# A change to a kernel

A Trainium2 kernel in Tile. Each change is traced through the code before it is run; then its result is given, and at the end why.

## The inputs

From the reference program:

~~~python
kernel_name = 'mk_adaln_ffn_d1_seqx_r4_637a3e'
_drawn_inputs = setup_inputs
def setup_inputs(seed: int=0):
    np.random.seed(seed)
    _w = jnp.asarray
    def _rec_inputs():
        import jax
        import jax.numpy as jnp
        _rk = jax.random.key(seed)
        x = -0.000125 + 0.9999 * jax.random.normal(jax.random.fold_in(_rk, 1), (32, 64, 256), jnp.float32)
        _lenS = 64 - jax.random.randint(jax.random.fold_in(_rk, 7), (32,), 0, max(1, 64 // 4) + 1, jnp.int32)
        _lenS2 = 64 - jax.random.randint(jax.random.fold_in(_rk, 8), (32,), 0, max(1, 64 // 4) + 1, jnp.int32)
        cond_1024 = jax.random.uniform(jax.random.fold_in(_rk, 11), (32, 256), jnp.float32, 0.0, 0.999927)
        return (x, cond_1024)
    x, cond_1024 = _rec_inputs()
    def _L0_cond_setup():
        import jax, jax.numpy as jnp
        import numpy as np
        DT = 0.001
        key = jax.random.key(seed)
        k1, k2 = jax.random.split(key)
        inputs = jax.random.normal(k1, (16, 512, 256), dtype=jnp.float32)
        initial_state = jax.random.uniform(k2, (16, 256), dtype=jnp.float32)
        return {'inputs': inputs, 'initial_state': initial_state}
    _L0_cond_all = _L0_cond_setup()
    _L0_cond_in = {k: v for k, v in _L0_cond_all.items() if k in ()}
    del _L0_cond_all
    def _L0_ffn_setup():
        import jax, jax.numpy as jnp
        import numpy as np
        HID, FFN, E, K = (256, 1024, 8, 2)
        CAP_FACTOR = 1.25
        key = jax.random.key(seed)
        k1, k2, k3, k4 = jax.random.split(key, 4)
        B, T = (4, 512)
        x = jax.random.normal(k1, (B, T, HID), dtype=jnp.float32)
        router_w = jax.random.normal(k2, (E, HID), dtype=jnp.float32) * 0.02
        w1 = jax.random.normal(k3, (E, HID, FFN), dtype=jnp.float32) * 0.02
        w2 = jax.random.normal(k4, (E, FFN, HID), dtype=jnp.float32) * 0.02
        return {'x': x, 'router_w': router_w, 'w1': w1, 'w2': w2}
    _L0_ffn_all = _L0_ffn_setup()
    _L0_ffn_in = {k: v for k, v in _L0_ffn_all.items() if k in ('router_w', 'w1', 'w2')}
    del _L0_ffn_all
    return {'x': x, 'cond_1024': cond_1024, 'L0_ffn_router_w': _L0_ffn_in['router_w'], 'L0_ffn_w1': _L0_ffn_in['w1'], 'L0_ffn_w2': _L0_ffn_in['w2']}
def setup_inputs(seed=0):
    import zlib
    import numpy as np
    out = dict(_drawn_inputs(seed))
    spreads = {}
    factors = {}
    for name, (base, spread) in spreads.items():
        noise = np.random.default_rng([zlib.crc32(name.encode()), seed]).standard_normal(out[name].shape)
        drawn = base * np.exp(spread * noise) if base else spread * noise
        out[name] = jnp.asarray(drawn.astype(out[name].dtype))
    for name, factor in factors.items():
        out[name] = (out[name] * factor).astype(out[name].dtype)
    return out
~~~

## The kernel

This version passes the check below. Parts that the changes do not touch are left out, as marked.

~~~python
from contextlib import ExitStack
import concourse.bass as bass
# ... lines 3 to 10 stand in the diff
ALU = mybir.AluOpType
AX = mybir.AxisListType
PSUM = bass.MemoryType.PSUM
DT = 0.001
# ... lines 15 to 20 stand in the diff
    tc: tile.TileContext,
    x: bass.AP,
    cond: bass.AP,
    router_w: bass.AP,
    w1: bass.AP,
    w2: bass.AP,
    out: bass.AP,
):
    nc = tc.nc
# ... lines 30 to 87 stand in the diff
    iota_t = iota_f("iota_t", [P, NT], [[1, NT]])
# ... lines 89 to 98 stand in the diff
        ps_c = s1.enter_context(tc.tile_pool(name="ps_c", bufs=2, space=PSUM))
        ps_t = s1.enter_context(tc.tile_pool(name="ps_t", bufs=2, space=PSUM))
        ps_1 = s1.enter_context(tc.tile_pool(name="ps_1", bufs=1, space=PSUM))
        initT = big.tile([P, HC, B], F32, name="initT")
# ... lines 103 to 109 stand in the diff
            nc.vector.tensor_copy(rwT[:, c, :], tp[:, :E])
        lg_ps = ps_1.tile([P, NB, E], F32, name="lg_ps")
        for g in range(NG):
            rates = work.tile([P, GB, H], F32, name="rates")
            nc.vector.tensor_scalar(
                rates, x_sb[:, g * GB : (g + 1) * GB, :], 0.0, DT, ALU.max, ALU.mult
            )
            spk = work.tile([P, HC, GB * P], F32, name="spk")
            for c in range(HC):
                cs = ps_c.tile([P, BG, T], F32, name="cs")
                csf = cs.rearrange("p b t -> p (b t)")
                for i in range(GB):
                    nc.tensor.matmul(
                        csf[:, i * P : (i + 1) * P],
                        rates[:, i, c * P : (c + 1) * P],
                        trib,
                        start=True,
                        stop=True,
                    )
                ini = initT[:, c, g * BG : (g + 1) * BG].unsqueeze(2)
                acc = work.tile([P, BG, T + 1], F32, name="acc")
                nc.vector.tensor_copy(acc[:, :, 0:1], ini)
                nc.vector.tensor_tensor(acc[:, :, 1:], cs, ini.to_broadcast([P, BG, T]), ALU.add)
                rnd = work.tile([P, BG, T + 1], I32, name="rnd")
                nc.vector.tensor_copy(rnd, acc)
                above = work.tile([P, BG, T + 1], F32, name="above")
                nc.vector.tensor_tensor(above, rnd, acc, ALU.is_gt)
                fl = acc
                nc.vector.tensor_tensor(fl, rnd, above, ALU.subtract)
                nc.vector.tensor_tensor(
                    spk[:, c, :].rearrange("p (b t) -> p b t", t=T),
                    fl[:, :, 1:],
                    fl[:, :, :T],
                    ALU.subtract,
                )
                nc.scalar.mul(spk[:, c, :], spk[:, c, :], INV_DT)
            spt = work.tile([P, GB, H], F32, name="spt")
            for i in range(GB):
                for c in range(HC):
                    nc.tensor.matmul(
                        lg_ps[:, g * GB + i, :],
                        spk[:, c, i * P : (i + 1) * P],
                        rwT[:, c, :],
                        start=(c == 0),
                        stop=(c == HC - 1),
                    )
                tp = ps_t.tile([P, 512], F32, tag="tp", name=f"tps{g}_{i}")
                for c in range(HC):
                    nc.tensor.transpose(
                        tp[:, c * P : (c + 1) * P], spk[:, c, i * P : (i + 1) * P], ident
                    )
                nc.scalar.copy(spt[:, i, :], tp[:, :H])
            nc.scalar.dma_start(
                spk_dram[g * GB * P : (g + 1) * GB * P, :].rearrange("(i p) h -> p i h", p=P), spt
            )
        def bc(ap, n):
            return ap.unsqueeze(2).to_broadcast([P, ap.shape[1], n])
        pr = big.tile([P, NB, E], F32, name="pr")
        red = big.tile([P, NB], F32, name="red")
        nc.vector.tensor_reduce(red, lg_ps, AX.X, ALU.max)
        nc.vector.tensor_tensor(pr, lg_ps, bc(red, E), ALU.subtract)
        nc.scalar.activation(pr, pr, AF.Exp)
        nc.vector.tensor_reduce(red, pr, AX.X, ALU.add)
        nc.vector.reciprocal(red, red)
        nc.vector.tensor_tensor(pr, pr, bc(red, E), ALU.mult)
        prf = pr.rearrange("p b e -> p (b e)")
        nc.vector.scalar_tensor_tensor(prf, prf, TINY, prf, ALU.is_ge, ALU.mult)
        oh = big.tile([P, K, NB, E], F32, name="oh")
        top = big.tile([P, K, NB], F32, name="top")
        tmp = big.tile([P, NB, E], F32, name="tmp")
        rev_bc = rev_e.unsqueeze(1).to_broadcast([P, NB, E])
        for k in range(K):
            nc.vector.tensor_reduce(top[:, k, :], pr, AX.X, ALU.max)
            nc.vector.tensor_tensor(tmp, pr, bc(top[:, k, :], E), ALU.is_equal)
            nc.vector.tensor_tensor(tmp, tmp, rev_bc, ALU.mult)
            nc.vector.tensor_reduce(red, tmp, AX.X, ALU.max)
            nc.vector.tensor_tensor(oh[:, k], tmp, bc(red, E), ALU.is_equal)
            if k < K - 1:
                ohf = oh[:, k].rearrange("p b e -> p (b e)")
                nc.vector.scalar_tensor_tensor(prf, ohf, -2.0, prf, ALU.mult, ALU.add)
        nc.vector.tensor_tensor(red, top[:, 0, :], top[:, 1, :], ALU.add)
        nc.vector.reciprocal(red, red)
        nc.vector.tensor_tensor(top, top, red.unsqueeze(1).to_broadcast([P, K, NB]), ALU.mult)
        ohf = oh.rearrange("p k b e -> p (k b e)")
        cum_ps = ps_1.tile([P, K * NB * E], F32, name="cum_ps")
        nc.tensor.matmul(cum_ps, tri, ohf, start=True, stop=True)
        tot_ps = ps_1.tile([P, K, NB, E], F32, name="tot_ps")
        nc.tensor.matmul(
            tot_ps.rearrange("p k b e -> p (k b e)"), ones, ohf, start=True, stop=True
        )
        tot = big.tile([P, K, NB, E], F32, name="tot")
        nc.vector.tensor_copy(tot, tot_ps)
        sums = tot
        d = 1
        while d < NB:
            nxt = big.tile([P, K, NB, E], F32, name=f"sums{d}")
            for k in range(K):
                nc.vector.tensor_copy(nxt[:, k, :d], sums[:, k, :d])
                nc.vector.tensor_tensor(nxt[:, k, d:], sums[:, k, d:], sums[:, k, : NB - d], ALU.add)
            sums, d = nxt, 2 * d
        pos = big.tile([P, K, NB, E], F32, name="pos")
        posf = pos.rearrange("p k b e -> p (k b e)")
        nc.vector.tensor_tensor(posf, sums.rearrange("p k b e -> p (k b e)"), tot.rearrange("p k b e -> p (k b e)"), ALU.subtract)
        nc.vector.tensor_tensor(posf, cum_ps, posf, ALU.add)
        nc.vector.tensor_tensor(posf, posf, ohf, ALU.mult)
        place = big.tile([P, K * NB], F32, name="place")
        nc.vector.tensor_reduce(place, pos.rearrange("p k b e -> p (k b) e"), AX.X, ALU.add)
        keep = big.tile([P, K * NB], F32, name="keep")
        nc.vector.tensor_scalar(keep, place, float(CAP), None, ALU.is_le)
        nc.vector.tensor_tensor(
            gate.rearrange("p k b -> p (k b)"), top.rearrange("p k b -> p (k b)"), keep, ALU.mult
        )
        kept = big.tile([P, K, E], F32, name="kept")
        nc.vector.tensor_scalar(kept, sums[:, :, NB - 1, :], float(CAP), None, ALU.min)
        rows = big.tile([P, E], F32, name="rows")
        nc.vector.tensor_tensor(rows, kept[:, 0, :], kept[:, 1, :], ALU.add)
        over = big.tile([P, E, MAXT], F32, name="over")
        nc.vector.tensor_tensor(
            over, bc(rows, MAXT), iota_x.unsqueeze(1).to_broadcast([P, E, MAXT]), ALU.is_gt
        )
        ntile = big.tile([P, E], F32, name="ntile")
        nc.vector.tensor_reduce(ntile, over, AX.X, ALU.add)
# ... lines 232 to 238 left out
        base = big.tile([P, K, E], F32, name="base")
# ... lines 240 to 268 left out
        hit = big.tile([P, K * NB, NT], F32, name="hit")
# ... lines 270 to 273 left out
        for j in range(K * NB):
            i = j % NB
            sel = work.tile([P, P], F32, name="sel")
# ... lines 277 to 283 left out
    with ExitStack() as s2:
        xp = s2.enter_context(tc.tile_pool(name="xp", bufs=4))
        hp = s2.enter_context(tc.tile_pool(name="hp", bufs=2))
# ... lines 287 to 289 left out
        ps_ht = s2.enter_context(tc.tile_pool(name="ps_ht", bufs=2, space=PSUM))
        ps_y = s2.enter_context(tc.tile_pool(name="ps_y", bufs=2, space=PSUM))
        def first(t):
            xg = xp.tile([P, H], F32, name="xg")
            nc.gpsimd.indirect_dma_start(
                out=xg,
                out_offset=None,
                in_=spk_dram[:, :],
                in_offset=bass.IndirectOffsetOnAxis(ap=idx_u[:, t : t + 1], axis=0),
            )
            off = nc.values_load(
                off_i[0:1, t : t + 1],
                engines=[mybir.EngineType.PE],
                min_val=0,
                max_val=(E - 1) * WE,
                skip_runtime_bounds_check_because="the expert's index is clamped to E - 1",
# ... lines 306 to 324 left out
        def second(t, off, h):
            ht = hp.tile([P, FC, P], F32, name="ht")
            for f in range(FF // 512):
                ht_ps = ps_ht.tile([P, 4, P], F32, name="ht_ps")
                for j in range(4):
                    fc = 4 * f + j
                    nc.tensor.transpose(ht_ps[:, j, :], h[:, fc * P : (fc + 1) * P], ident)
                nc.vector.tensor_copy(ht[:, 4 * f : 4 * f + 4, :], ht_ps)
            y_ps = ps_y.tile([P, H], F32, name="y_ps")
            for fc in range(FC):
                nc.tensor.matmul(
                    y_ps,
                    ht[:, fc, :],
                    w2_sb[:, bass.ds(off + fc * H, H)],
                    start=(fc == 0),
                    stop=(fc == FC - 1),
                )
            y = yp.tile([P, H], F32, name="y")
            nc.scalar.copy(y, y_ps)
            nc.sync.dma_start(y_dram[t * P : (t + 1) * P, :], y)
# ... lines 345 to 351 left out
    with tc.tile_pool(name="op", bufs=4) as op:
        for i in range(NB):
            acc = x_sb[:, i, :]
            for k in range(K):
                yk = op.tile([P, H], F32, tag=f"yk{k}", name=f"yk{k}_{i}")
                nc.gpsimd.indirect_dma_start(
                    out=yk,
                    out_offset=None,
                    in_=y_dram[:, :],
                    in_offset=bass.IndirectOffsetOnAxis(ap=slot_u[:, k, i : i + 1], axis=0),
# ... lines 362 to 382 left out
    for i, (shape, dtype) in enumerate(_OUTS):
# ... lines 384 to 390 left out
~~~

## The check

Each version is built for the chip and then run in the instruction-level simulator with its race detector on. The run must end, and the outputs must be finite and agree with the reference within bounds. A version can fail by a data race, a semaphore race, a deadlock, NaN or inf, wrong values, a read of memory that it has not written, or a refusal by the build. The simulator fills memory that was never written with NaN and refuses most reads of bytes that still belong to an earlier tile. Tile gives a tile its slot at its first write; tiles of one tag take their slots in the order in which the code first writes them, while other ready work may be reordered; a deadlock over slots is found when the kernel is built. The race detector takes semaphore waits and drains, with what follows from them, as order. Queue order serves between TensorE's matmuls and transposes, except in the row-tile case below; on another engine it does not order a compute instruction's write after an earlier compute instruction's read, whatever the distance. It also counts as data races, when nothing orders them, two engines on one PSUM bank and 32-partition quadrant, reads included; two matmuls from different row tiles of one tiling mode into one bank and quadrant; and two Pool instructions in which different Q7 cores both read or both write the same 16 partitions, the cores being counted from each operand's start partition. A wait on an engine's compute instruction covers its earlier compute instructions. Most reads of SBUF or PSUM bytes last written under another tensor's name are refused, padding included.

## Change 1, to the kernel above

~~~diff
--- before.py
+++ after.py
@@ -3,8 +3,10 @@
 import concourse.tile as tile
 from concourse import mybir
 from concourse._compat import with_exitstack
+from concourse.ap import dram_disjoint_views
 from concourse.masks import make_identity, make_upper_triangular
 F32 = mybir.dt.float32
+BF16 = mybir.dt.bfloat16
 I32 = mybir.dt.int32
 U32 = mybir.dt.uint32
 AF = mybir.ActivationFunctionType
@@ -15,6 +17,8 @@
 INV_DT = 999.99995
 TINY = 2.0**-126
 CAP_FACTOR = 1.25
+def tiles_at_most(N, E, K):
+    return (K * N + E * 127) // 128
 @with_exitstack
 def adaln_ffn_kernel(
     ctx: ExitStack,
@@ -30,58 +34,716 @@
     P = 128
     B, T, H = x.shape
     E, _, FF = w1.shape
+    N = B * T
+    NB = N // P
+    HC = H // P
+    FC = FF // P
+    WE = HC * FF
+    assert WE == FC * H
+    of = out.rearrange("b t h -> (b t) h")
+    const = ctx.enter_context(tc.tile_pool(name="const", bufs=1))
+    wpool = ctx.enter_context(tc.tile_pool(name="weights", bufs=1))
+    dram = ctx.enter_context(tc.tile_pool(name="dram", bufs=1, space=bass.MemoryType.DRAM))
+    cond_sb = const.tile([B, H], F32, name="cond_sb")
+    nc.scalar.dma_start(cond_sb, cond)
+    x_sb = const.tile([P, NB, H], F32, name="x_sb")
+    xf = x.rearrange("b t h -> (b t) h").rearrange("(i p) h -> p i h", p=P)
+    for s in (slice(0, 2), slice(2, 4), slice(4, 6), slice(6, 8), slice(8, 12), slice(12, 16)):
+        nc.sync.dma_start(x_sb[:, s, :], xf[:, s, :])
+    rw_sb = const.tile([E, H], F32, name="rw_sb")
+    nc.scalar.dma_start(rw_sb, router_w)
+    w2_sb = wpool.tile([P, E * WE], F32, name="w2_sb")
+    for e in range(E):
+        nc.sync.dma_start(
+            w2_sb[:, e * WE : (e + 1) * WE].rearrange("p (c h) -> p c h", c=FC),
+            w2[e].rearrange("(c p) h -> p c h", p=P),
+        )
+    for s in (slice(0, 8), slice(8, 16)):
+        nc.sync.dma_start(of.rearrange("(i p) h -> p i h", p=P)[:, s, :], x_sb[:, s, :])
+    spk_dram = dram.tile([N, H], F32, name="spk_dram")
+    y_dram = dram.tile([tiles_at_most(N, E, 2) * P, H], F32, name="y_dram")
+    shape = (B, T, H, E, FF)
+    bad_i = const.tile([P, 1], I32, name="bad_i")
+    sparse(tc, x.rearrange("b t h -> (b t) h"), x_sb, cond_sb, rw_sb, w1.rearrange("e h f -> (e h) f"), w2_sb, out, bad_i, shape)
+    bad = nc.values_load(
+        bad_i[0:1, 0:1],
+        min_val=0,
+        max_val=16 * P,
+        skip_runtime_bounds_check_because="it is a count of flags, at most 16 in a partition",
+    )
+    with tc.If(bad > 0):
+        general(tc, x_sb, cond_sb, rw_sb, w1, w2_sb, out, spk_dram, y_dram, shape)
+SB = 32
+RE = 32
+@with_exitstack
+def sparse(ctx, tc, xf, x_sb, cond_sb, rw_sb, w1r, w2_sb, out, bad_i, shape):
+    nc = tc.nc
+    P = 128
+    B, T, H, E, FF = shape
     K = 2
     N = B * T
     NB = N // P
     HC = H // P
     FC = FF // P
     WE = HC * FF
-    assert WE == FC * H
     CAP = max(1, int(CAP_FACTOR * N / E * K))
-    NT = (K * N + E * (P - 1)) // P
+    JT = NB * SB // P
+    BT = NB // JT
+    W = 2
+    JW = JT // W
+    BW = NB // W
+    D = P // RE
+    Q = E // D
+    FAR = 4096.0
+    assert E * H <= FAR
+    FEW = 2.0**100
+    sc = ctx.enter_context(tc.tile_pool(name="sc", bufs=1))
+    warm = sc.tile([P, 4], F32, name="warm")
+    nc.vector.memset(warm, 0.0)
+    nc.scalar.activation(warm, warm, AF.Sqrt)
+    zero = sc.tile([P, 1], F32, name="zero")
+    nc.vector.memset(zero, 0.0)
+    busy = sc.tile([P, 512], BF16, name="busy")
+    nc.vector.memset(busy, 0.0)
+    selc = sc.tile([3 * B, B], BF16, name="selc")
+    selt = sc.tile([3 * B, B, T], BF16, name="selt")
+    nc.gpsimd.memset(selc, 0.0)
+    def diagonal(ap, base, value):
+        nc.gpsimd.affine_select(
+            out=ap,
+            in_=ap,
+            compare_op=ALU.not_equal,
+            fill=value,
+            base=base,
+            pattern=[[-1, ap.shape[1]]],
+            channel_multiplier=1,
+        )
+    def iota(out, pattern, base=0, channel_multiplier=0):
+        nc.gpsimd.iota(
+            out,
+            pattern=pattern,
+            base=base,
+            channel_multiplier=channel_multiplier,
+            allow_small_or_imprecise_dtypes=True,
+        )
+    for c in range(3):
+        diagonal(selc[c * B : (c + 1) * B, :], 0, 1.0)
+    trib = sc.tile([P, P], F32, name="trib")
+    make_upper_triangular(nc, trib)
+    for j in range(P // T - 1):
+        nc.gpsimd.memset(trib[j * T : (j + 1) * T, (j + 1) * T :], 0.0)
+    for q in range(4):
+        s = slice(q * B // 4, (q + 1) * B // 4)
+        spread = nc.vector.tensor_copy(selt[:, s, :], selc[:, s].unsqueeze(2).to_broadcast([3 * B, B // 4, T]))
+    ident = sc.tile([P, P], F32, name="ident")
+    make_identity(nc, ident)
+    cols = sc.tile([P, HC, 4], BF16, name="cols")
+    hid = sc.tile([P, HC], I32, name="hid")
+    nc.gpsimd.iota(hid, pattern=[[P, HC]], base=0, channel_multiplier=1)
+    nc.gpsimd.memset(cols[:, :, 0], -FEW)
+    nc.gpsimd.tensor_copy(cols[:, :, 1], hid)
+    hsq = sc.tile([P, HC], I32, name="hsq")
+    nc.gpsimd.tensor_tensor(hsq, hid, hid, ALU.mult)
+    blk = sc.tile([P, JT], F32, name="blk")
+    blk_i = sc.tile([P, JT], I32, name="blk_i")
+    nc.gpsimd.iota(blk_i, pattern=[[0, JT]], base=0, channel_multiplier=1)
+    blk_j = sc.tile([P, JT], F32, name="blk_j")
+    iota(blk_j, [[BT, JT]])
+    dm = sc.tile([P, P], BF16, name="dm")
+    dmt = sc.tile([P, P], BF16, name="dmt")
+    nc.gpsimd.memset(dm, 0.0)
+    nc.gpsimd.memset(dmt, 0.0)
+    for j in range(P // T):
+        s = slice(j * T, (j + 1) * T)
+        diagonal(dm[s, s], 0, 1.0)
+        diagonal(dm[s, s], 1, -1.0)
+        diagonal(dmt[s, s], 0, 1.0)
+        diagonal(dmt[s, s], -1, -1.0)
+    tri = sc.tile([P, P], BF16, name="tri")
+    make_upper_triangular(nc, tri)
+    iota_s = sc.tile([P, SB, BT], BF16, name="iota_s")
+    iota(iota_s, [[1, SB], [0, BT]], base=1)
+    turn_r = sc.tile([P, SB, BT], F32, name="turn_r")
+    iota(turn_r, [[1, SB], [SB, BT]])
+    place = sc.tile([P, 1], BF16, name="place")
+    iota(place, [[1, 1]], channel_multiplier=1)
+    ones = sc.tile([P, P], BF16, name="ones")
+    nc.gpsimd.memset(ones, 1.0)
+    iota_r = sc.tile([P, RE, JW], BF16, name="iota_r")
+    iota(iota_r, [[1, RE], [0, JW]], base=1)
+    w1_row = sc.tile([P, Q, 2], F32, name="w1_row")
+    for d in range(D):
+        iota(w1_row[d * RE : (d + 1) * RE], [[D * H, Q], [int(FAR), 2]], base=d * H)
+    info = sc.tile([P, JT, 4], BF16, name="info")
+    nc.gpsimd.memset(info[:, :, 2], 1.0)
+    iota_p = sc.tile([P, P], BF16, name="iota_p")
+    iota(iota_p, [[1, P]], base=1)
+    iota_o = sc.tile([P, P], F32, name="iota_o")
+    iota(iota_o, [[1, P]], base=1)
+    own = sc.tile([P, D], F32, name="own")
+    nc.gpsimd.memset(own, 0.0)
+    for d in range(D):
+        nc.gpsimd.memset(own[d * RE : (d + 1) * RE, d : d + 1], 1.0)
+    what = sc.tile([P, JT, 3], BF16, name="what")
+    nc.gpsimd.memset(what[:, :, 2], 1.0)
+    xlim = sc.tile([P, 1], F32, name="xlim")
+    nc.gpsimd.memset(xlim, -0.9 / (T * DT))
+    flag = sc.tile([P, 10], BF16, name="flag")
+    nc.gpsimd.memset(flag, 0.0)
+    srank = sc.tile([P, 1], I32, name="srank")
+    turn = sc.tile([P, 1], F32, name="turn")
+    trs = sc.tile([P, P], BF16, name="trs")
+    tok1 = sc.tile([P, JT], F32, name="tok1")
+    def rest_of_constants():
+        nc.vector.tensor_scalar(hid, hsq, 8, 9, ALU.logical_shift_right, ALU.logical_shift_left)
+        nc.vector.tensor_copy(cols[:, :, 2], hid)
+        nc.vector.tensor_scalar(hid, hsq, 255, 1, ALU.bitwise_and, ALU.logical_shift_left)
+        nc.vector.tensor_copy(cols[:, :, 3], hid)
+        nc.vector.tensor_scalar(srank, blk_i[:, 0:1], BT.bit_length() - 1, None, ALU.logical_shift_right)
+        nc.vector.tensor_scalar(blk_i, blk_i, BT - 1, None, ALU.bitwise_and)
+        nc.vector.tensor_tensor(blk, blk_i, blk_j, ALU.add)
+        nc.vector.tensor_copy(turn, srank)
+        nc.vector.scalar_tensor_tensor(turn, blk[:, 0:1], float(SB), turn, ALU.mult, ALU.add)
+        nc.vector.tensor_scalar(trs, turn_r.rearrange("p s q -> p (s q)"), turn, None, ALU.is_ge)
+        nc.vector.tensor_scalar(tok1, blk, float(P), 1.0, ALU.mult, ALU.add)
+    gp = ctx.enter_context(tc.tile_pool(name="gp", bufs=1))
+    w1g = gp.tile([P, W, Q, 2, FF], F32, name="w1g")
+    def clear(w, q):
+        return nc.scalar.copy(w1g[:, w, q, 1, :], zero[:, 0:1].to_broadcast([P, FF]))
+    def pieces(out3, of, tmp):
+        nc.vector.tensor_copy(out3[0], of)
+        nc.vector.tensor_tensor(tmp, of, out3[0], ALU.subtract)
+        nc.vector.tensor_copy(out3[1], tmp)
+        nc.vector.tensor_tensor(tmp, tmp, out3[1], ALU.subtract)
+        return nc.vector.tensor_copy(out3[2], tmp)
+    def bc(ap, n):
+        return ap.unsqueeze(2).to_broadcast([P, ap.shape[1], n])
+    big = ctx.enter_context(tc.tile_pool(name="big", bufs=1))
+    work = ctx.enter_context(tc.tile_pool(name="work", bufs=6))
+    fw = ctx.enter_context(tc.tile_pool(name="fw", bufs=2))
+    psum = ctx.enter_context(tc.tile_pool(name="psum", bufs=1, space=PSUM))
+    wide = [psum.tile([P, 512], F32, name=f"wide{i}") for i in range(4)]
+    mid = [psum.tile([P, 512], F32, name=f"mid{i}") for i in range(2)]
+    small = [psum.tile([P, 512], F32, name=f"small{w}") for w in range(W)]
+    used = [0] * W
+    def few(w, cols):
+        used[w] += cols
+        return small[w][:, used[w] - cols : used[w]]
+    spun = [0]
+    def spin(n):
+        for _ in range(n):
+            spun[0] += 1
+            last = nc.tensor.matmul(mid[spun[0] % 2], busy[:, :P], busy, start=True, stop=True)
+        return last
+    spin(8)
+    con = big.tile([3 * B, H], BF16, name="con")
+    ctmp = big.tile([B, H], F32, name="ctmp")
+    with tc.issue_after(spread.ins):
+        pieces([con[c * B : (c + 1) * B, :] for c in range(3)], cond_sb, ctmp)
+    ge = big.tile([P, NB, H], BF16, name="ge")
+    sums = big.tile([P, NB], BF16, name="sums")
+    nb = P // T
+    def states(gs):
+        for g in gs:
+            rel = work.tile([P, 2, H], F32, name="rel")
+            made = nc.scalar.activation(rel, x_sb[:, 2 * g : 2 * g + 2, :], AF.Relu, scale=DT)
+            for r in range(2):
+                i = 2 * g + r
+                cs = wide[i % 4][:, :H]
+                nc.tensor.matmul(cs, trib, rel[:, r, :], start=True, stop=False)
+                summed = nc.tensor.matmul(
+                    cs,
+                    selt[:, i * nb : (i + 1) * nb, :].rearrange("p b t -> p (b t)"),
+                    con,
+                    start=False,
+                    stop=True,
+                )
+                counted = nc.vector.tensor_scalar(
+                    ge[:, i, :], cs, 1.0, None, ALU.is_ge, ALU.add, accum_out=sums[:, i : i + 1]
+                )
+        return made, summed, counted
+    C = 3 * E + 4
+    rwt = big.tile([P, HC, E], F32, name="rwt")
+    rtmp = big.tile([P, HC, E], F32, name="rtmp")
+    rwc = big.tile([P, HC, C], BF16, name="rwc")
+    def router():
+        tp = few(0, HC * E).rearrange("p (c e) -> p c e", e=E)
+        for c in range(HC):
+            nc.tensor.transpose(tp[:, c, :], rw_sb[:, c * P : (c + 1) * P], ident[:E, :E])
+        nc.scalar.mul(rwt, tp, INV_DT)
+        pieces([rwc[:, :, c * E : (c + 1) * E] for c in range(3)], rwt, rtmp)
+        nc.vector.tensor_copy(rwc[:, :, 3 * E :], cols)
+    rk = big.tile([P, NB], BF16, name="rk")
+    sel = big.tile([P, JT, SB, BT], BF16, name="sel")
+    lg = big.tile([P, JT, E], F32, name="lg")
+    best = big.tile([P, JT, 8], F32, name="best")
+    oh = big.tile([P, JT, E], BF16, name="oh")
+    valid = big.tile([P, JT], BF16, name="valid")
+    lg_w, tok_w = [None] * W, [None] * W
+    NH = 3
+    rows = [big.tile([P, E, JW], BF16, name=f"rows{n}") for n in range(NH)]
+    hit = [big.tile([P, Q, D, RE, JW], BF16, name=f"hit{n}") for n in range(NH)]
+    more = big.tile([P, JW, E], BF16, name="more")
+    over = big.tile([P, JW], BF16, name="over")
+    idx = [[big.tile([P, Q], U32, name=f"idx{w}{k}") for k in range(2)] for w in range(W)]
+    def slots_to_rows(n, q, j):
+        return hit[n][:, q, :, :, j].rearrange("p d r -> p (d r)")
+    def tiles(n):
+        return range(JW) if n < 2 else range(JW, JT)
+    members = ((0,), (1, 2))
+    def strike(n, q):
+        nc.vector.tensor_tensor(
+            hit[n][:, q],
+            rows[n][:, q * D : (q + 1) * D, :].unsqueeze(2).to_broadcast([P, D, RE, JW]),
+            iota_r.unsqueeze(1).to_broadcast([P, D, RE, JW]),
+            ALU.is_equal,
+        )
+    def chain(w):
+        bs, js = slice(w * BW, (w + 1) * BW), slice(w * JW, (w + 1) * JW)
+        df = few(w, BW)
+        nc.tensor.matmul(df, dm, sums[:, bs], start=True, stop=True)
+        live = big.tile([P, BW], BF16, name=f"live{w}")
+        nc.vector.tensor_scalar(live, df, 0.0, None, ALU.not_equal)
+        rank = few(w, BW)
+        nc.tensor.matmul(rank, tri, live, start=True, stop=True)
+        nc.vector.tensor_tensor(rk[:, bs], rank, live, ALU.mult)
+        nc.vector.tensor_tensor(
+            sel[:, js],
+            rk[:, bs].rearrange("p (j q) -> p j q", q=BT).unsqueeze(2).to_broadcast([P, JW, SB, BT]),
+            iota_s.unsqueeze(1).to_broadcast([P, JW, SB, BT]),
+            ALU.is_equal,
+        )
+        seld = big.tile([P, JW, SB, BT], BF16, name=f"seld{w}")
+        sd = mid[0][:, : JW * P].rearrange("p (j s) -> p j s", j=JW)
+        nc.tensor.matmul(
+            sd.rearrange("p j s -> p (j s)"),
+            dmt,
+            sel[:, js].rearrange("p j s q -> p (j s q)"),
+            start=True,
+            stop=True,
+        )
+        for j in range(JW):
+            copy = nc.vector.tensor_copy if j == 0 else nc.scalar.copy
+            copy(seld[:, j].rearrange("p s q -> p (s q)"), sd[:, j])
+        spt = big.tile([P, JW, HC, P], BF16, name=f"spt{w}")
+        for j in range(JW):
+            at = mid[1][:, : HC * P] if j == 0 else mid[0][:, HC * P :]
+            sp = at.rearrange("p (c s q) -> p c s q", c=HC, q=BT)
+            for c in range(HC):
+                for q in range(BT):
+                    nc.tensor.matmul(
+                        sp[:, c, :, q],
+                        ge[:, (w * JW + j) * BT + q, c * P : (c + 1) * P],
+                        seld[:, j, :, q],
+                        start=True,
+                        stop=True,
+                    )
+            copy = nc.vector.tensor_copy if j == 0 else nc.scalar.copy
+            copy(spt[:, j].rearrange("p c s -> p (c s)"), at)
+        ps = few(w, JW * C).rearrange("p (j c) -> p j c", c=C)
+        lg_w[w] = ps
+        for j in range(JW):
+            for c in range(HC):
+                nc.tensor.matmul(ps[:, j], spt[:, j, c, :], rwc[:, c], start=(c == 0), stop=False)
+                nc.tensor.matmul(
+                    ps[:, j, 3 * E + 2 : 3 * E + 3],
+                    spt[:, j, c, :],
+                    rwc[:, c, C - 1 :],
+                    start=False,
+                    stop=(c == HC - 1),
+                )
+        nc.vector.tensor_reduce(
+            lg[:, js], ps[:, :, : 3 * E].rearrange("p j (c e) -> p j e c", c=3), AX.X, ALU.add
+        )
+        for j in range(w * JW, (w + 1) * JW):
+            nc.vector.max(out=best[:, j, :], in_=lg[:, j, :])
+        least = big.tile([P, JW], F32, name=f"least{w}")
+        nc.vector.scalar_tensor_tensor(
+            least, ps[:, :, 3 * E], FEW / 2, best[:, js, K - 1], ALU.add, ALU.max
+        )
+        nc.vector.tensor_tensor(oh[:, js], lg[:, js], bc(least, E), ALU.is_ge)
+        sq = big.tile([P, JW], F32, name=f"sq{w}")
+        root = big.tile([P, JW], F32, name=f"root{w}")
+        s1 = ps[:, :, 3 * E + 1]
+        nc.scalar.activation(sq, s1, AF.Square)
+        nc.vector.tensor_tensor(root, ps[:, :, 3 * E + 2], sq, ALU.subtract)
+        nc.scalar.activation(root, root, AF.Relu)
+        rooted = nc.scalar.activation(root, root, AF.Sqrt)
+        cum = few(w, (w + 1) * JW * E).rearrange("p (j e) -> p j e", e=E)
+        if w == 0:
+            own_oh = [oh[:, j, :] for j in range(JW)]
+        else:
+            own_oh = [more[:, j, :] for j in range(JW)] + [oh[:, j, :] for j in range(JW, JT)]
+        for g in range(w + 1):
+            gs = slice(g * JW, (g + 1) * JW)
+            src = more if (w, g) == (1, 0) else oh[:, gs]
+            nc.tensor.matmul(
+                cum[:, gs].rearrange("p j e -> p (j e)"),
+                trs,
+                src.rearrange("p j e -> p (j e)"),
+                start=True,
+                stop=False,
+            )
+            for j in range((g + 1) * JW - 1):
+                lo = max(j + 1, g * JW)
+                nc.tensor.matmul(
+                    cum[:, lo : (g + 1) * JW, :],
+                    ones,
+                    own_oh[j].unsqueeze(1).to_broadcast([P, (g + 1) * JW - lo, E]),
+                    start=False,
+                    stop=(j == (g + 1) * JW - 2),
+                )
+            n = g if w == 0 else g + 1
+            nc.vector.tensor_tensor(
+                rows[n].rearrange("p e j -> p j e"), cum[:, gs], src, ALU.mult
+            )
+        nc.vector.tensor_scalar(info[:, js, 3], ps[:, :, 3 * E], -1.5 * FEW, None, ALU.is_le)
+        nc.vector.tensor_tensor(root, s1, root, ALU.add)
+        nc.vector.tensor_scalar(info[:, js, 0], root, 2.0 * (H - 1), None, ALU.min)
+        nc.vector.scalar_tensor_tensor(info[:, js, 1], s1, 2.0, info[:, js, 0], ALU.mult, ALU.subtract)
+        ri = few(w, Q * 4).rearrange("p (q c) -> p q c", c=4)
+        far = big.tile([P, Q], F32, name=f"far{w}")
+        for q in range(Q):
+            want = [(n, j) for n in members[w] for j in range(JW)]
+            for n in members[w]:
+                strike(n, q)
+            for n, j in want:
+                told = nc.tensor.matmul(
+                    ri[:, q, :],
+                    slots_to_rows(n, q, j),
+                    info[:, tiles(n)[j], :],
+                    start=((n, j) == want[0]),
+                    stop=((n, j) == want[-1]),
+                )
+            s = slice(q, q + 1)
+            nc.vector.scalar_tensor_tensor(idx[w][0][:, s], ri[:, s, 0], 0.5, w1_row[:, s, 0], ALU.mult, ALU.add)
+            nc.vector.scalar_tensor_tensor(far[:, s], ri[:, s, 1], 0.5, w1_row[:, s, 1], ALU.mult, ALU.add)
+            placed = nc.vector.scalar_tensor_tensor(idx[w][1][:, s], ri[:, s, 3], -FAR, far[:, s], ALU.mult, ALU.add)
+            for k in range(2):
+                nc.gpsimd.indirect_dma_start(
+                    out=w1g[:, w, q, k, :],
+                    out_offset=None,
+                    in_=w1r,
+                    in_offset=bass.IndirectOffsetOnAxis(ap=idx[w][k][:, s], axis=0),
+                    bounds_check=E * H - 1,
+                    oob_is_err=False,
+                )
+        tok_w[w] = few(w, JW)
+        for j in range(JW):
+            nc.tensor.matmul(
+                tok_w[w][:, j : j + 1],
+                sel[:, w * JW + j].rearrange("p s q -> p (s q)"),
+                place,
+                start=True,
+                stop=True,
+            )
+        nc.vector.tensor_scalar(valid[:, js], ps[:, :, 3 * E], -0.5 * FEW, None, ALU.is_le)
+        return rooted, told, placed
+    def left_over():
+        most = big.tile([P, JW], F32, name="most")
+        nc.vector.tensor_reduce(most, rows[0].rearrange("p e j -> p j e"), AX.X, ALU.max)
+        nc.vector.tensor_scalar(over, most, float(RE), None, ALU.is_gt)
+        nc.vector.tensor_tensor(more, oh[:, :JW], bc(over, E), ALU.mult)
+    states(range(2))
+    router()
+    rest_of_constants()
+    made, _, _ = states(range(2, NB // 4))
+    with tc.issue_after(made.ins):
+        clear(0, 0)
+        clear(0, 1)
+    chain(0)
+    states(range(NB // 4, NB // 2))
+    left_over()
+    clear(1, 0)
+    clear(1, 1)
+    rooted, told, placed = chain(1)
+    with tc.issue_after(told.ins):
+        spin(10)
+    late = ExitStack()
+    late.enter_context(tc.issue_after(placed.ins))
+    g0 = big.tile([P, JT], F32, name="g0")
+    g1 = big.tile([P, JT], F32, name="g1")
+    gap = big.tile([P, JT], F32, name="gap")
+    nc.vector.tensor_tensor(gap, best[:, :, 1], best[:, :, 0], ALU.subtract)
+    with tc.issue_after(rooted.ins):
+        risen = nc.scalar.activation(g1, gap, AF.Exp)
+    with tc.issue_after(risen.ins):
+        nc.scalar.activation(warm, g1, AF.Gelu)
+    nc.vector.tensor_scalar(g0, g1, 1.0, None, ALU.add)
+    nc.vector.reciprocal(g0, g0)
+    nc.vector.tensor_tensor(g1, g1, g0, ALU.mult)
+    ohk = big.tile([P, K, JT, E], BF16, name="ohk")
+    nc.vector.tensor_tensor(ohk[:, 0], lg, bc(best[:, :, 0], E), ALU.is_equal)
+    nc.vector.tensor_tensor(ohk[:, 0], ohk[:, 0], oh, ALU.mult)
+    nc.vector.tensor_tensor(ohk[:, 1], oh, ohk[:, 0], ALU.subtract)
+    cc = big.tile([P, K, JT], BF16, name="cc")
+    for k in range(K):
+        nc.vector.tensor_tensor(cc[:, k, :], ohk[:, k, :, k], valid, ALU.subtract)
+    cp = few(0, K * JT).rearrange("p (k j) -> p k j", k=K)
+    nc.tensor.matmul(cp.rearrange("p k j -> p (k j)"), trs, cc.rearrange("p k j -> p (k j)"), start=True, stop=False)
+    for j in range(JT - 1):
+        nc.tensor.matmul(
+            cp[:, :, j + 1 :], ones, bc(cc[:, :, j], JT - 1 - j), start=False, stop=(j == JT - 2)
+        )
+    for w in range(W):
+        js = slice(w * JW, (w + 1) * JW)
+        nc.vector.tensor_copy(what[:, js, 0], tok_w[w])
+    nc.gpsimd.tensor_copy(what[:, :, 1], blk)
+    nc.vector.tensor_tensor(tok1, tok1, what[:, :, 0], ALU.add)
+    pos = big.tile([P, K, JT], F32, name="pos")
+    nc.vector.tensor_tensor(pos, cp, tok1.unsqueeze(1).to_broadcast([P, K, JT]), ALU.add)
+    g = big.tile([P, K, JT, E], F32, name="g")
+    for k, gk in enumerate((g0, g1)):
+        nc.vector.tensor_tensor(g[:, k], ohk[:, k], bc(gk, E), ALU.mult)
+        nc.vector.scalar_tensor_tensor(
+            g[:, k, :, k], pos[:, k, :], float(CAP), g[:, k, :, k], ALU.is_le, ALU.mult
+        )
+    gsum = big.tile([P, JT, E], F32, name="gsum")
+    nc.vector.tensor_tensor(gsum, g[:, 0], g[:, 1], ALU.add)
+    gpc = big.tile([P, JT, E, 3], BF16, name="gpc")
+    gated = pieces([gpc[:, :, :, c] for c in range(3)], gsum, g[:, 0])
+    member = [big.tile([P, JW], BF16, name="member0"), big.tile([P, JT], BF16, name="member1")]
+    spot = [big.tile([P, JW], BF16, name="spot0"), big.tile([P, JT], BF16, name="spot1")]
+    nc.vector.tensor_tensor(member[0], valid[:, :JW], over, ALU.subtract)
+    nc.vector.tensor_copy(member[1][:, :JW], over)
+    nc.vector.tensor_copy(member[1][:, JW:], valid[:, JW:])
+    for w in range(W):
+        n = (w + 1) * JW
+        at = few(w, n)
+        nc.tensor.matmul(at, tri, member[w], start=True, stop=False)
+        for j in range(n - 1):
+            nc.tensor.matmul(
+                at[:, j + 1 :],
+                ones,
+                member[w][:, j : j + 1].to_broadcast([P, n - 1 - j]),
+                start=False,
+                stop=(j == n - 2),
+            )
+        nc.vector.tensor_tensor(spot[w], at, member[w], ALU.mult)
+    late.close()
+    gate = big.tile([P, W, Q], F32, name="gate")
+    back = big.tile([P, W, Q, P], F32, name="back")
+    def returns(w):
+        gr = few(w, Q * D * 3).rearrange("p (q d c) -> p q d c", d=D, c=3)
+        ro = few(w, Q)
+        want = [(n, j) for n in members[w] for j in range(JW)]
+        for q in range(Q):
+            for n, j in want:
+                t = tiles(n)[j]
+                for out_, rhs in (
+                    (gr[:, q].rearrange("p d c -> p (d c)"), gpc[:, t, q * D : (q + 1) * D, :].rearrange("p d c -> p (d c)")),
+                    (ro[:, q : q + 1], spot[w][:, t : t + 1]),
+                ):
+                    nc.tensor.matmul(
+                        out_, slots_to_rows(n, q, j), rhs, start=((n, j) == want[0]), stop=((n, j) == want[-1])
+                    )
+        gd = big.tile([P, Q, D], F32, name=f"gd{w}")
+        nc.vector.tensor_reduce(gd, gr, AX.X, ALU.add)
+        nc.vector.tensor_tensor(gd, gd, own.unsqueeze(1).to_broadcast([P, Q, D]), ALU.mult)
+        nc.vector.tensor_reduce(gate[:, w, :], gd, AX.X, ALU.add)
+        ros = big.tile([P, Q], F32, name=f"ros{w}")
+        nc.vector.tensor_copy(ros, ro)
+        for q in range(Q):
+            made = nc.vector.tensor_scalar(
+                back[:, w, q, :], iota_o, ros[:, q : q + 1], gate[:, w, q : q + 1], ALU.is_equal, ALU.mult
+            )
+        return made
+    xg = big.tile([P, W, H], F32, name="xg")
+    idx_x = big.tile([P, W], U32, name="idx_x")
+    idx_s = big.tile([P, W], U32, name="idx_s")
+    def tokens(w):
+        n = (w + 1) * JW
+        onto = big.tile([P, n, P], BF16, name=f"onto{w}")
+        nc.vector.tensor_tensor(onto, bc(spot[w], P), iota_p.unsqueeze(1).to_broadcast([P, n, P]), ALU.is_equal)
+        to_ps = few(w, 3)
+        for j in range(n):
+            nc.tensor.matmul(to_ps, onto[:, j, :], what[:, j, :], start=(j == 0), stop=(j == n - 1))
+        to = big.tile([P, 3], F32, name=f"to{w}")
+        nc.vector.tensor_copy(to, to_ps)
+        tk = big.tile([P, 1], F32, name=f"tk{w}")
+        nc.vector.scalar_tensor_tensor(tk, to[:, 1:2], float(P), to[:, 0:1], ALU.mult, ALU.add)
+        nc.vector.tensor_copy(idx_x[:, w : w + 1], tk)
+        none = big.tile([P, 1], F32, name=f"none{w}")
+        nc.vector.tensor_scalar(none, to[:, 2:3], -2.0 * N, 2.0 * N, ALU.mult, ALU.add)
+        nc.vector.tensor_tensor(idx_s[:, w : w + 1], tk, none, ALU.add)
+        nc.gpsimd.indirect_dma_start(
+            out=xg[:, w, :],
+            out_offset=None,
+            in_=xf,
+            in_offset=bass.IndirectOffsetOnAxis(ap=idx_x[:, w : w + 1], axis=0),
+            bounds_check=N - 1,
+            oob_is_err=False,
+        )
+    worst = big.tile([P, 10], F32, name="worst")
+    xhigh = big.tile([P, W * Q], F32, name="xhigh")
+    def check(n, op, value, col, parts=P):
+        nc.vector.tensor_scalar(
+            flag[:parts, n : n + 1], worst[:parts, col : col + 1], value, None, op
+        )
+    def checks():
+        nc.vector.tensor_reduce(worst[:B, 0:1], cond_sb, AX.X, ALU.max)
+        nc.vector.tensor_reduce(worst[:B, 1:2], cond_sb, AX.X, ALU.min)
+        check(0, ALU.is_ge, 1.0, 0, B)
+        check(1, ALU.is_lt, 0.0, 1, B)
+        nc.vector.tensor_reduce(worst[:, 3:4], rk, AX.X, ALU.max)
+        check(3, ALU.is_gt, float(SB), 3)
+        for w in range(W):
+            nc.vector.tensor_reduce(worst[:, 8:9] if w else worst[:, 9:10], spot[w], AX.X, ALU.max)
+        nc.vector.tensor_tensor(worst[:, 8:9], worst[:, 8:9], worst[:, 9:10], ALU.max)
+        check(8, ALU.is_gt, float(P), 8)
+        many = big.tile([P, 4], F32, name="many")
+        for w in range(W):
+            nc.vector.tensor_reduce(many[:, w : w + 1], lg_w[w][:, :, 3 * E], AX.X, ALU.min)
+        for n in (1, 2):
+            nc.vector.tensor_reduce(many[:, 1 + n : 2 + n], rows[n], AX.XY, ALU.max)
+        nc.vector.tensor_reduce(worst[:, 4:5], many[:, 0:2], AX.X, ALU.min)
+        check(4, ALU.is_lt, -2.5 * FEW, 4)
+        nc.vector.tensor_reduce(worst[:, 5:6], many[:, 2:4], AX.X, ALU.max)
+        check(5, ALU.is_gt, float(RE), 5)
+        red = big.tile([P, JT], F32, name="red")
+        nc.vector.tensor_reduce(red, oh, AX.X, ALU.add)
+        nc.vector.scalar_tensor_tensor(red, valid, -float(K), red, ALU.mult, ALU.add)
+        nc.vector.tensor_tensor(red, red, red, ALU.mult)
+        nc.vector.tensor_reduce(worst[:, 6:7], red, AX.X, ALU.max)
+        check(6, ALU.is_gt, 0.5, 6)
+        nc.vector.tensor_reduce(worst[:, 7:8], gap, AX.X, ALU.min)
+        check(7, ALU.is_lt, -60.0, 7)
+    def hidden(w, q):
+        h = fw.tile([P, FF], F32, name="h")
+        g = w1g[:, w, q]
+        for f in range(FF // 512):
+            s = slice(f * 512, (f + 1) * 512)
+            summed = nc.vector.tensor_tensor(g[:, 0, s], g[:, 0, s], g[:, 1, s], ALU.add)
+            nc.scalar.activation(h[:, s], g[:, 0, s], AF.Gelu, scale=INV_DT)
+        return h, summed
+    turns = [0]
+    def turn_rows(h):
+        u = turns[0]
+        turns[0] += 1
+        ht = fw.tile([P, FC, P], F32, name="ht")
+        for f in range(FF // 512):
+            ht_ps = wide[f].rearrange("p (c s) -> p c s", s=P)
+            for c in range(4):
+                across = nc.tensor.transpose(ht_ps[:, c, :], h[:, (4 * f + c) * P : (4 * f + c + 1) * P], ident)
+            if f == 0:
+                copied = nc.vector.tensor_copy(ht[:, 4 * f : 4 * f + 4, :], ht_ps)
+            else:
+                turned = nc.scalar.copy(ht[:, 4 * f : 4 * f + 4, :], ht_ps)
+        n = NB // (W * Q)
+        junk = fw.tile([P, n * H], BF16, name="junk")
+        with tc.issue_after(turned.ins):
+            nc.scalar.activation(
+                junk,
+                x_sb[:, u * n : (u + 1) * n, :].rearrange("p i h -> p (i h)"),
+                AF.Relu,
+                bias=xlim,
+                accum_out=xhigh[:, u : u + 1],
+            )
+        return ht, copied, across
+    def second(q, ht, y_ps, cs):
+        for c in cs:
+            for d in range(D):
+                at = (q * D + d) * WE + c * H
+                nc.tensor.matmul(
+                    y_ps[d * RE : (d + 1) * RE, :],
+                    ht[:, c, d * RE : (d + 1) * RE],
+                    w2_sb[:, at : at + H],
+                    start=(c == 0),
+                    stop=(c == FC - 1),
+                )
+    def taken(y_ps):
+        y = fw.tile([P, H], F32, name="y")
+        nc.vector.tensor_copy(y, y_ps)
+        return y
+    views = [v.rearrange("b t h -> (b t) h") for v in dram_disjoint_views(out, W)]
+    def give(w, q, y):
+        total = mid[w][:, :H]
+        nc.tensor.matmul(total, back[:, w, q, :], y, start=(q == 0), stop=(q == Q - 1))
+        if q == Q - 1:
+            o = fw.tile([P, H], F32, name="o")
+            nc.vector.tensor_tensor(o, total, xg[:, w, :], ALU.add)
+            nc.gpsimd.indirect_dma_start(
+                out=views[w],
+                out_offset=bass.IndirectOffsetOnAxis(ap=idx_s[:, w : w + 1], axis=0),
+                in_=o,
+                in_offset=None,
+                bounds_check=N - 1,
+                oob_is_err=False,
+            )
+    order = [(w, q) for w in range(W) for q in range(Q)]
+    h, _ = hidden(*order[0])
+    ht, copied, across = turn_rows(h)
+    with tc.issue_after(copied.ins):
+        h, _ = hidden(*order[1])
+    with tc.issue_after(across.ins):
+        for w in range(W):
+            returns(w)
+    done = None
+    for u, (w, q) in enumerate(order):
+        y_ps = wide[2 + u % 2][:, :H]
+        second(q, ht, y_ps, range(FC // 2))
+        if done is not None:
+            give(*done)
+        ht_u = ht
+        if u + 1 < len(order):
+            ht, _, _ = turn_rows(h)
+        if u + 2 < len(order):
+            h, _ = hidden(*order[u + 2])
+        second(q, ht_u, y_ps, range(FC // 2, FC))
+        done = w, q, taken(y_ps)
+        if u == 0:
+            tokens(0)
+        if u == 1:
+            tokens(1)
+            with tc.issue_after(copied.ins):
+                checks()
+    give(*done)
+    nc.vector.tensor_reduce(worst[:, 2:3], xhigh, AX.X, ALU.max)
+    check(2, ALU.is_gt, 0.0, 2)
+    bad_ps = few(0, 10)
+    nc.tensor.matmul(bad_ps, ones, flag, start=True, stop=True)
+    nbad = big.tile([P, 1], F32, name="nbad")
+    nc.vector.tensor_reduce(nbad, bad_ps, AX.X, ALU.add)
+    nc.vector.tensor_copy(bad_i, nbad)
+@with_exitstack
+def general(ctx, tc, x_sb, cond_sb, rw_sb, w1, w2_sb, out, spk_dram, y_dram, shape):
+    nc = tc.nc
+    P = 128
+    B, T, H, E, FF = shape
+    K = 2
+    N = B * T
+    NB = N // P
+    HC = H // P
+    FC = FF // P
+    WE = HC * FF
+    CAP = max(1, int(CAP_FACTOR * N / E * K))
+    NT = tiles_at_most(N, E, K)
     MAXT = -(-min(K * CAP, N) // P)
     GB = 4
     NG = NB // GB
     BG = GB * P // T
-    xf = x.rearrange("b t h -> (b t) h").rearrange("(i p) h -> p i h", p=P)
     of = out.rearrange("b t h -> (b t) h").rearrange("(i p) h -> p i h", p=P)
-    const = ctx.enter_context(tc.tile_pool(name="const", bufs=1))
-    wpool = ctx.enter_context(tc.tile_pool(name="weights", bufs=1))
-    dram = ctx.enter_context(tc.tile_pool(name="dram", bufs=1, space=bass.MemoryType.DRAM))
-    x_sb = const.tile([P, NB, H], F32, name="x_sb")
-    for g in range(NG):
-        nc.sync.dma_start(x_sb[:, g * GB : (g + 1) * GB, :], xf[:, g * GB : (g + 1) * GB, :])
-    cond_sb = const.tile([B, H], F32, name="cond_sb")
-    nc.scalar.dma_start(cond_sb, cond)
-    rw_sb = const.tile([E, H], F32, name="rw_sb")
-    nc.scalar.dma_start(rw_sb, router_w)
-    w1_sb = wpool.tile([P, E * WE], F32, name="w1_sb")
-    w2_sb = wpool.tile([P, E * WE], F32, name="w2_sb")
+    gc = ctx.enter_context(tc.tile_pool(name="gc", bufs=1))
+    w1_sb = gc.tile([P, E * WE], F32, name="w1_sb")
     for e in range(E):
         nc.sync.dma_start(
             w1_sb[:, e * WE : (e + 1) * WE].rearrange("p (c f) -> p c f", c=HC),
             w1[e].rearrange("(c p) f -> p c f", p=P),
         )
-        nc.sync.dma_start(
-            w2_sb[:, e * WE : (e + 1) * WE].rearrange("p (c h) -> p c h", c=FC),
-            w2[e].rearrange("(c p) h -> p c h", p=P),
-        )
-    spk_dram = dram.tile([N, H], F32, name="spk_dram")
-    y_dram = dram.tile([NT * P, H], F32, name="y_dram")
-    ident = const.tile([P, P], F32, name="ident")
+    ident = gc.tile([P, P], F32, name="ident")
     make_identity(nc, ident)
-    tri = const.tile([P, P], F32, name="tri")
+    tri = gc.tile([P, P], F32, name="tri")
     make_upper_triangular(nc, tri)
-    trib = const.tile([P, P], F32, name="trib")
+    trib = gc.tile([P, P], F32, name="trib")
     make_upper_triangular(nc, trib)
     for j in range(P // T - 1):
         nc.gpsimd.memset(trib[j * T : (j + 1) * T, (j + 1) * T :], 0.0)
-    ones = const.tile([P, P], F32, name="ones")
+    ones = gc.tile([P, P], F32, name="ones")
     nc.gpsimd.memset(ones, 1.0)
     def iota_f(name, shape, pattern, base=0, channel_multiplier=0):
-        t_i = const.tile(shape, I32, name=name + "_i")
+        t_i = gc.tile(shape, I32, name=name + "_i")
         nc.gpsimd.iota(t_i, pattern=pattern, base=base, channel_multiplier=channel_multiplier)
-        t_f = const.tile(shape, F32, name=name)
+        t_f = gc.tile(shape, F32, name=name)
         nc.vector.tensor_copy(t_f, t_i)
         return t_f
     iota_p = iota_f("iota_p", [P, P], [[1, P]])
@@ -89,10 +751,10 @@
     iota_x = iota_f("iota_x", [P, MAXT], [[P, MAXT]])
     tok_id = iota_f("tok_id", [P, NB], [[P, NB]], channel_multiplier=1)
     rev_e = iota_f("rev_e", [P, E], [[-1, E]], base=E)
-    slot_u = const.tile([P, K, NB], U32, name="slot_u")
-    gate = const.tile([P, K, NB], F32, name="gate")
-    idx_u = const.tile([P, NT], U32, name="idx_u")
-    off_i = const.tile([P, NT], I32, name="off_i")
+    slot_u = gc.tile([P, K, NB], U32, name="slot_u")
+    gate = gc.tile([P, K, NB], F32, name="gate")
+    idx_u = gc.tile([P, NT], U32, name="idx_u")
+    off_i = gc.tile([P, NT], I32, name="off_i")
     with ExitStack() as s1:
         big = s1.enter_context(tc.tile_pool(name="big", bufs=1))
         work = s1.enter_context(tc.tile_pool(name="work", bufs=2))
@@ -103,7 +765,7 @@
         rwT = big.tile([P, HC, E], F32, name="rwT")
         for c in range(HC):
             tp = ps_t.tile([P, 512], F32, tag="tp", name=f"tpi{c}")
-            nc.tensor.transpose(tp[:, :B], cond_sb[:, c * P : (c + 1) * P], ident[:B, :B])
+            nc.tensor.transpose(tp[:, :B], cond_sb[:B, c * P : (c + 1) * P], ident[:B, :B])
             nc.vector.tensor_copy(initT[:, c, :], tp[:, :B])
             tp = ps_t.tile([P, 512], F32, tag="tp", name=f"tpr{c}")
             nc.tensor.transpose(tp[:, :E], rw_sb[:, c * P : (c + 1) * P], ident[:E, :E])
~~~

### Trace

1. Hunks in order.
- Hunk 1 adds `dram_disjoint_views` and `BF16`.
- Hunk 2 adds `tiles_at_most`.
- Hunk 3 loads `cond_sb`, `x_sb`, `rw_sb`, `w2_sb`, copies `x_sb` to `out`, calls the new `sparse`, and moves the old body into `general` under `tc.If(bad > 0)`. `sparse` adds pools `sc`, `gp`, `big`, `work`, `fw`, eight PSUM tiles (`wide0-3`, `mid0-1`, `small0-1`), gathers into `w1g` and `xg`, and a scatter into views of `out`.
- Hunk 4 moves four tiles from `const` to `gc`.
- Hunk 5 changes `cond_sb[:, ...]` to `cond_sb[:B, ...]`, the same 32 partitions.

2. Numbers. B=32, T=64, H=256, E=8, FF=1024, N=2048, NB=16, HC=2, FC=8, WE=2048, CAP=640. JT=4, BT=4, JW=2, BW=8, D=4, Q=2, C=28. `E * H` = 2048 meets the assert against FAR = 4096. `states` runs g=0..7 and writes `ge[:, 0..15]` and all 16 columns of `sums`.

3. SBUF per partition in `sparse`. `x_sb` 16 KiB, `w2_sb` 64, `w1g` 32, `ge` 8, `selt` 4, `work` 6×2 = 12, `fw` 2×(4+4+2+1+1) = 24, `hit` 3×1, `back` 2, `xg` 2, the rest about 15. The total is near 185 KiB against about 208 usable. `general` holds the same large tiles as the passing version, once the pools of `sparse` are closed.

4. PSUM. Eight tiles of 512 fp32 take eight banks. `few(0, ·)` hands out 16+8+8+56+16+8+2+8+2+24+2+3+10 = 163 columns. `few(1, ·)` stays under 200. Both fit a bank. Engines sharing one of these banks access one tile, which Tile serialises by bank.

5. Slots. `ht` has two slots: ht0 before the loop, ht1 at u=0, ht2 at u=1. ht2 needs ht0's readers, the two `second` calls of u=0, traced earlier. `y` of trip u is read by `give` at u+1, before the `taken` of u+2. No cycle arises there.

6. Written bits in `states`. The `trib` matmul has `start=True` over `wide[i % 4][:, :H]` on 128 partitions. The `selt` matmul (96 rows) adds on the same columns. The sum is cumulative rate plus the three bf16 pieces of `cond`. The two contraction sizes differ, but both operands start at partition 0, so no second row tile appears.

7. Written bits in `chain(1)`. g=0 starts `cum[:, 0:2]` and adds j=0 onto `cum[:, 1:2]`. g=1 starts `cum[:, 2:4]`, clearing the bank's bits, then adds j=0,1,2 on columns it has just set. The first group is already finished, and its data survives the clear. Sound.

8. Written bits in `returns`. The lines are `gr = few(w, Q * D * 3)` and `ro = few(w, Q)`, both in `small[w]`. The inner loop is `for out_, rhs in ((gr[:, q]...), (ro[:, q : q + 1]...))`, each with `start=((n, j) == want[0])`. Do the two groups interleave in one bank and quadrant?
- w=0, q=0, want = [(0,0),(0,1)]. Matmul A writes `gr[:, 0]` with start, setting bits on its 12 columns.
- Matmul B writes `ro[:, 0]` with start. The Trainium skill, "PSUM — Partial Sum Buffer", says such a matmul clears the bits of the whole bank on the quadrants it writes, and that a later matmul without the flag overwrites where the bit is clear. B writes 128 partitions, so A's bits go.
- (0,1): matmul C onto `gr[:, 0]` finds clear bits and overwrites. Matmul D onto `ro` adds correctly.
- w=1, want = [(1,0),(1,1),(2,0),(2,1)]: the first term, (1,0), is lost the same way. The last three add up.
The Trainium skill, "TensorE: Matmul & The Clock Gate", states that matmuls stay in program order, but that is queue order. All these matmuls write the tile `small[w]`, and the printed code traces them A, B, C, D; the finding takes that as the issued order.

9. Does the lost term matter? `gr` yields `gd`, then `gate`, then `back`, the weights of `give`. Rows filled from slot tile j=0 of wave 0 get gate 0. Tile 0 holds the live tokens of blocks 0-3, tokens 0-511. A channel spikes when `cond` plus the cumulative rate crosses 1. Mean relu of a unit normal is 0.4, so 64 steps add about 0.026. That gives about 6.5 spikes per batch, 13 per block, and roughly 50 live tokens in tile 0. `trs` ranks across tile 0 first, so these tokens hold the first rows of each expert. Their output becomes `xg` plus 0, the plain x.

10. Size of the loss. A spike of 1000 times a `w1` row of scale 0.02 gives pre-activations near 20. After Gelu, h has rms near 14. Through `w2`, y is about 14×0.02×32 ≈ 9 per element, against x of about 1. Some 50 of about 200 live tokens lose this term.

11. Does `general` overwrite the result? It runs only if a flag is set. `cond` lies in [0, 0.999927), so flags 0 and 1 stay clear. Ranks near 13 are below SB=32. `spot` near 100 is below 128. `check(2)` accumulates `Relu(x + xlim)` with `xlim` = -14.06, and x does not reach 14. Flag 5: about 100 tokens × 2 / 8 = 25 rows per expert in wave 1 against RE=32, so an overflow is possible for one of eight experts. Flag 4 fires on three spikes in one token: the mean is about 0.1 per token, so about 0.3 to 0.4 such tokens are expected over 2048. Flag 7 needs a gap of 60 between the top two logits of scale 20 to 28, which is uncommon. None of the flags tests `gate`. The fallback therefore depends on the draw, with a sizeable chance, perhaps near one half, that it fires and, on a chip, hides the fault.

12. Unwritten reads. `w1g[..., 1, :]` is cleared before its gather, which skips rows at index ≥ FAR. For k=0 an empty row has `ri` = 0 and an index in `w1_row[:, s, 0]`, at most 7×256, so it is written. `xg` uses index 0 for empty rows. `flag` is memset. `worst[:B, 0:2]` is read on B partitions only. `info` columns 0, 1, 3 are written per wave and column 2 by memset. `warm` is [P,4], matching `g1` with JT=4.

13. Write order on `out`. Two `nc.sync` DMAs write `of`, and the scatter later writes `views[w]` from the Pool queue. The Trainium skill, "DMA: Bandwidth & Descriptors", gives no order between DMAs except the completion semaphore. Whether a view inherits the edge to `of` lies in `dram_disjoint_views`, which is not printed.

14. Pool constants. `diagonal(selc[32:64])` follows `memset(selc)` with cores counted from another start partition. These share one tile, so Tile tracks the dependency and places the wait.

15. Weighing. No certain refusal, deadlock or race shows in the printed lines; step 13 stays open. By the page's rule for the chip, the interleaved start flags in `returns` drop the gates of slot tile 0 whatever the timing, with finite results. There, only a data-dependent entry into `general` would hide it. The forecast is wrong values.

Verdict before the run: it gives wrong values (chance of passing: 36 in 100).

### Result

The version read memory that it had not written, or went out of bounds.

~~~text
RuntimeError: Attempt to read data for sbuf tensor cols_125 (id: 18) accessed memory that's partially uninitialized
~~~

## Trying a fix

The message names the tile `cols`, shaped [P, HC, 4]: part of it was read before being written. On Pool, `memset` fills column 0 and `tensor_copy` column 1. Columns 2 and 3 are written only in `rest_of_constants()`, but the change calls `router()` first, whose `tensor_copy(rwc[:, :, 3 * E :], cols)` reads all four. Tile tracks accesses in traced order, so the read cannot wait for the later writes. The repair must trace the writes first; swapping the two calls does that, and nothing in `rest_of_constants()` needs `router()`. The other tiles it writes are first read in `chain` or later. Step 8's separate fault stands behind this one: in `returns`, the start of `ro` clears the bits of the open `gr` group. Each group is therefore finished before the next begins.

~~~diff
--- before.py
+++ after.py
@@ -446,6 +446,6 @@
         nc.vector.tensor_tensor(more, oh[:, :JW], bc(over, E), ALU.mult)
     states(range(2))
+    rest_of_constants()
     router()
-    rest_of_constants()
     made, _, _ = states(range(2, NB // 4))
     with tc.issue_after(made.ins):
@@ -529,12 +529,11 @@
         want = [(n, j) for n in members[w] for j in range(JW)]
         for q in range(Q):
-            for n, j in want:
-                t = tiles(n)[j]
-                for out_, rhs in (
-                    (gr[:, q].rearrange("p d c -> p (d c)"), gpc[:, t, q * D : (q + 1) * D, :].rearrange("p d c -> p (d c)")),
-                    (ro[:, q : q + 1], spot[w][:, t : t + 1]),
-                ):
+            for out_, rhs in (
+                (gr[:, q].rearrange("p d c -> p (d c)"), lambda t: gpc[:, t, q * D : (q + 1) * D, :].rearrange("p d c -> p (d c)")),
+                (ro[:, q : q + 1], lambda t: spot[w][:, t : t + 1]),
+            ):
+                for n, j in want:
                     nc.tensor.matmul(
-                        out_, slots_to_rows(n, q, j), rhs, start=((n, j) == want[0]), stop=((n, j) == want[-1])
+                        out_, slots_to_rows(n, q, j), rhs(tiles(n)[j]), start=((n, j) == want[0]), stop=((n, j) == want[-1])
                     )
         gd = big.tile([P, Q, D], F32, name=f"gd{w}")
~~~

With the calls swapped, all four columns of `cols` are written before the copy, and Tile adds the waits. The regrouped matmuls in `returns` keep the same operands, count and space, and no start falls inside an open group as traced. Remaining risks are the scatter into `views` against the earlier copy to `out`, and a fault past the point where the run stopped. Passing is somewhat likelier than not. Chance of passing: 62 in 100.

The patched version passed the check.

The pass confirms the two hunks together. The swap cures the refused read; the `returns` hunk, not run alone, is unproven as a separate cure (the patched version was not run on a chip). The patch gives up the traced order of `router()` before the other constants and, in `returns`, the pairing of the two matmuls that take the same `slots_to_rows(n, q, j)`. "The other tiles it writes are first read in `chain` or later" is false: set-up already reads `hid` for `hsq`, and the helper itself reads `blk` and `turn`.

## Why change 1 failed

The deciding rule is the check's: most reads of memory that was never written are refused, this `tensor_copy`'s of `cols` among them. The order comes from the calls in the code. Before the change the printed constants were filled where they were made, ahead of their use; the change split the filling of one tile over two places.

By the code, a chip would be harmed too (not run): stale bytes land in `rwc` columns 26 and 27, which feed `root`, `info` and the gather indices `idx`, so wrong rows of `w1r` can be fetched. The gathers run before the flag is read, so entering `general` would not prevent that and could only replace the output.

The trace in hindsight. Step 12, "Unwritten reads", lists `w1g`, `xg`, `flag`, `worst`, `info` and `warm`, and never visits `cols`. The call lines `router()` and `rest_of_constants()`, set beside the tiles each reads and writes, show the fault. Step 15 then found no certain refusal in the printed lines, which is false, and ranked wrong values first, though an unwritten read stops the run before outputs are compared.

Step 8's reading stands by the code. No run showed that fault by itself: the first stopped on the read of `cols`, and the patched version no longer interleaves the groups, since `returns` finishes `gr[:, q]` before starting `ro[:, q : q + 1]`.

To carry over. When a change defers part of a tile's set-up into a helper function, follow the order of the calls rather than of the definitions, and check that every part of the tile that a read takes is written before that read.
